# A change to a kernel

A Trainium2 kernel in raw Bass. Each change is traced through the code before it is run; then its result is given, and at the end why.

## The inputs

From the reference program:

~~~python
kernel_name = 'mk_adj_preln_d1_adj_r2_9347f2'
_drawn_inputs = setup_inputs
def setup_inputs(seed: int=0):
    np.random.seed(seed)
    _w = jnp.asarray
    def _rec_inputs():
        import jax
        import jax.numpy as jnp
        _gk = jax.random.key(seed)
        x = 7.22e-05 + 1 * jax.random.normal(jax.random.fold_in(_gk, 1), (32, 256, 512), jnp.float32)
        _a = jax.random.bernoulli(jax.random.fold_in(_gk, 2), 0.0078125, (32, 256, 256))
        _a = jnp.logical_or(_a, jnp.swapaxes(_a, -1, -2))
        _a = jnp.logical_or(_a, jnp.eye(256, dtype=bool))
        _af = _a.astype(jnp.float32)
        _af = _af * jax.random.uniform(jax.random.fold_in(_gk, 3), (32, 256, 256), jnp.float32, 0.05, 4.42607)
        adj = _af
        return (x, adj)
    x, adj = _rec_inputs()
    def _L0_gnn_setup():
        import jax, jax.numpy as jnp
        import numpy as np
        NUM_HEADS = 16
        key = jax.random.key(seed)
        ks = jax.random.split(key, 7)
        B, N, D = (16, 256, 512)
        return {'x': jax.random.normal(ks[0], (B, N, D), dtype=jnp.float32), 'spatial_encoding': jax.random.normal(ks[1], (B, N, N), dtype=jnp.float32), 'edge_encoding': jax.random.normal(ks[2], (B, N, N), dtype=jnp.float32), 'Wq': jax.random.normal(ks[3], (D, D), dtype=jnp.float32) * D ** (-0.5), 'Wk': jax.random.normal(ks[4], (D, D), dtype=jnp.float32) * D ** (-0.5), 'Wv': jax.random.normal(ks[5], (D, D), dtype=jnp.float32) * D ** (-0.5), 'Wo': jax.random.normal(ks[6], (D, D), dtype=jnp.float32) * D ** (-0.5)}
    _L0_gnn_all = _L0_gnn_setup()
    _L0_gnn_in = {k: v for k, v in _L0_gnn_all.items() if k in ('Wq', 'Wk', 'Wv', 'Wo')}
    del _L0_gnn_all
    return {'x': x, 'adj': adj, 'L0_gnn_Wq': _L0_gnn_in['Wq'], 'L0_gnn_Wk': _L0_gnn_in['Wk'], 'L0_gnn_Wv': _L0_gnn_in['Wv'], 'L0_gnn_Wo': _L0_gnn_in['Wo']}
def setup_inputs(seed=0):
    import zlib
    import numpy as np
    out = dict(_drawn_inputs(seed))
    spreads = {}
    factors = {'L0_gnn_Wq': 3.433, 'L0_gnn_Wk': 3.386}
    for name, (base, spread) in spreads.items():
        noise = np.random.default_rng([zlib.crc32(name.encode()), seed]).standard_normal(out[name].shape)
        drawn = base * np.exp(spread * noise) if base else spread * noise
        out[name] = jnp.asarray(drawn.astype(out[name].dtype))
    for name, factor in factors.items():
        out[name] = (out[name] * factor).astype(out[name].dtype)
    return out
~~~

## The kernel

This version passes the check below. Parts that the changes do not touch are left out, as marked.

~~~python
import concourse.bass as bass
from concourse import mybir
from contextlib import ExitStack
F32 = mybir.dt.float32
F16 = mybir.dt.float16
I32 = mybir.dt.int32
ACT = mybir.ActivationFunctionType
ALU = mybir.AluOpType
AX = mybir.AxisListType
NB, N, D, H = 32, 256, 512, 16
HD = D // H
P = 128
NU = N // P
NC = D // P
HC = P // HD
EPS = 1e-5
H_UP = 10
W_UP = 14
DOWN = 2.0 ** -19
UP = H_UP + W_UP - 19
K_UP = 16.0 * D ** -0.5
K_SUM_DOWN = 1.0 / N
Y_C = ()
YJ = HC - 1
X_BEFORE = [sum(not (c in Y_C and j == YJ) for c in range(NC) for j in range(HC) if HC * c + j < h) for h in range(H + 1)]
X_HEADS = X_BEFORE[H]
X_RING = 5
JOBS = ("q01", "q23", "k01", "k23", "v0", "v1", "o0", "o1")
NJ = len(JOBS)
class Slot:
    def __init__(self, i, off, prev, cur, nxt):
        self.i, self.off = i, off
        self.prev, self.cur, self.nxt = prev, cur, nxt
        self.first = i == 0 and off == -1 if isinstance(i, int) else False
    def batch(self, d):
        return 2 * self.i + (self.off + d)
    def par(self, d):
        return (self.off + d) % 2
    def half(self, d):
        return self.i + (self.off + d) // 2
    def has(self, d):
        return {-1: self.prev, 0: self.cur, 1: self.nxt}[d]
    def uses(self, j):
        return self.prev if j in (6, 7) else self.nxt
def emit(nc, x_d, adj_d, wq_d, wk_d, wv_d, wo_d, out_d):
# ... lines 46 to 49 left out
    with ctx:
        def sb(name, shape, dt=F32):
            return ctx.enter_context(nc.sbuf_tensor(name, shape, dt))
        def sem(name):
            return ctx.enter_context(nc.semaphore(name))
        ident = sb("ident", [P, P])
# ... lines 56 to 91 left out
        logits = sb("logits", [P, 4, NU, N])
        probs = sb("probs", [P, 4, NU, N])
        row_min = sb("row_min", [P, 2, NU, H])
        row_sum = sb("row_sum", [P, 2, NU, H])
# ... lines 96 to 99 left out
        norm_t = sb("norm_t", [P, N])
        o_norm = sb("o_norm", [P, 2, N])
        p16 = sb("p16", [P, 2, HC, 2, NU * N], F16)
        pt16 = sb("pt16", [P, 2, HC, 4 * NU, P], F16)
        o_hi = sb("o_hi", [P, 2, NC, N], F16)
        o_lo = sb("o_lo", [P, 2, NC, N], F16)
        ps = ctx.enter_context(nc.psum_tensor("ps", [P, 8, 512], F32))
        S_BANK, PV_BANK, PJ_BANK, AUX_BANK = 0, 4, 5, 7
        W_BANKS, TOP_COL = 4, P
        w_in = [sem(f"w_in{w}") for w in range(4)]
        x_in = [sem(f"x_in{i}") for i in range(X_RING)]
        adj_in = [sem(f"adj_in{i}") for i in range(2)]
        out_done = [sem(f"out_done{i}") for i in range(2)]
        consts_set = sem("consts_set")
        ident_set = sem("ident_set")
        consts_dve = sem("consts_dve")
        w_max_found = sem("w_max_found")
        ones_set = sem("ones_set")
        w_row_turned = sem("w_row_turned")
        w_row_max_found = sem("w_row_max_found")
        w_top_found = sem("w_top_found")
        scale_step = sem("scale_step")
        scales_ready = sem("scales_ready")
        wt_ready = sem("wt_ready")
        wt_hi_taken = sem("wt_hi_taken")
        wt_taken = sem("wt_taken")
# ... lines 126 to 138 left out
        scores_ready = sem("scores_ready")
        logits_ready = sem("logits_ready")
        probs_ready = sem("probs_ready")
        pv_done = sem("pv_done")
        p_hi = sem("p_hi")
        p_split = sem("p_split")
# ... lines 145 to 148 left out
        norm_ready = sem("norm_ready")
        norm_turned = sem("norm_turned")
        norm_taken = sem("norm_taken")
        o_ready = sem("o_ready")
        o_hi_ready = sem("o_hi_ready")
        o_split = sem("o_split")
        def need(eng, s, value):
            if isinstance(value, int) and value <= 0:
                return
            eng.wait_ge(s, value)
        def by_dma(h):
            return h % HC != YJ or h // HC not in Y_C
        def x_count(b, h):
            return X_HEADS * b + X_BEFORE[h]
        def turns_of(b, c, k):
            cs = [x for x in range(NC) if x % 2 == c % 2 and by_dma(HC * x + k)]
            return len(cs) * b + len([x for x in cs if x < c])
        AUX_USES = [("h", 0, 0), ("h", 0, 1)]
        for b in range(-1, NB + 1):
            slot_uses = [(0, ("y", b - 1, NC - 1)), (4, ("y", b, 0)), (8, ("y", b, 1)), (12, ("y", b, 2)),
                         (13, ("row", b + 1))]
            slot_uses += [(9, ("h", b + 2, 0)), (12, ("h", b + 2, 1))] if b < 0 else \
                         [(5, ("h", b + 2, 0)), (9, ("h", b + 2, 1))]
            for at, key in sorted(slot_uses):
                if 0 <= key[1] < NB and not (key[0] == "y" and key[2] not in Y_C):
                    AUX_USES.append(key)
        AUX_NO = {key: n for n, key in enumerate(AUX_USES)}
        def aux_before(*key):
            return AUX_NO[key]
        def aux_after(*key):
            return AUX_NO[key] + 1
        def pj_full_at(t, j):
            return NJ * t.batch(1) + (j + 1)
        def pj_taken_at(t, j):
            return (NJ // 2) * t.batch(1) + (j // 2 + 1)
        def full_step(t, j):
            if t.nxt:
                return 3 if j == 5 and not t.prev else 1
            return {6: 7, 7: 1}[j]
        def taken_step(t, j):
            if t.nxt:
                return 2 if j in (4, 5) and t.batch(1) < 2 else 1
            return 4
        def bank_free_at(t, j):
            return pj_taken_at(t, j) - (1 if t.nxt else 4)
        def head(t, s):
            d = s // H
            return (d, s % H) if t.has(d) else (None, None)
        def group(t, c):
            d = c // NC
            return (d, c % NC) if t.has(d) else (None, None)
        def residuals(t, s):
            if not t.nxt and s in (10, 12):
                return [(t.batch(-1), (s - 10) // 2)]
            if t.nxt and t.prev and s == 14:
                return [(t.batch(-1), 0)]
            if t is not tail and t.batch(-2) >= 0 and s == 0:
                return [(t.batch(-2), 1)]
            return []
        def later(t, d):
            return t.nxt and t.batch(d) < NB
        def turn_h_steps(t):
            return (9, 12) if t.first else (5, 9)
        def round_h_steps(t):
            return (9, 12) if t.first else (5, 9)
        def take_h_steps(t):
            return (9, 12) if t.first else (6, 11)
        WO_STEP = 11
        def job_at(t, s):
            if t.first and s >= H // 2:
                return s // 2 - 2 if s >= 12 else None
            if not t.nxt:
                return s // 2 + 2 if s in range(8, 12) else None
            return s // 2
        def v_steps(t):
            return ((14, 16) if t.first else (10, 12))
        first = Slot(0, -1, False, False, True)
        second = Slot(0, 0, False, True, True)
        def pair(i):
            a = Slot(i, 1, True, True, True)
            return a, Slot(i, 2, True, True, True)
        last = Slot(0, NB - 1, True, True, False)
        tail = Slot(0, NB, True, False, False)
        LOOPS = (NB - 2) // 2
        def run(eng, slot):
            slot(first)
            slot(second)
            for i in range(LOOPS):
                for t in pair(i):
                    slot(t)
            slot(last)
            slot(tail)
        block = ctx.enter_context(nc.Block())
        @block.sync
        def _(sp):
            def load_w(w, w_d):
                sp.dma_start(w_nat[:, w], w_d.rearrange("(o p) k -> p o k", p=P)).then_inc(w_in[w], 16)
            sp.dma_start(xs[:, 0], xv[0]).then_inc(x_in[0], 16)
            load_w(0, wq_d)
            load_w(1, wk_d)
            load_w(2, wv_d)
            sp.dma_start(xs[:, 1], xv[1]).then_inc(x_in[1], 16)
            sp.dma_start(adj_raw[:, 0], av[0]).then_inc(adj_in[0], 16)
            load_w(3, wo_d)
            def turn(t, s):
                d, h = head(t, s)
                if d is None or not by_dma(h):
                    return
                c, k = h // HC, h % HC
                sp.wait_ge(p_split, x_count(t.batch(d), h) + 1)
                need(sp, pv_done, NC * t.batch(d) + (c - 1))
                sp.dma_start_transpose(pt16[:, c % 2, k], p16[:, c % 2, k].rearrange("p l n -> p (l n)"))\
                  .then_inc(pt16_in[c % 2][k], 16)
            def slot(t):
                for s in range(H):
                    turn(t, s - 1)
                    if s == 0 and later(t, 2):
                        need(sp, adj_scaled, t.batch(1))
                        need(sp, adj_checked, t.batch(1))
# ... lines 268 to 276 left out
            for i in range(2):
                sp.wait_ge(out_done[i], 16 * NU * (NB // 2))
        @block.gpsimd
        def _(pool):
            g = nc.gpsimd
            g.memset(ident[:], 0.0).then_inc(consts_set, 1)
            g.memset(minus_half[:], -0.5).then_inc(consts_set, 1)
            pool.wait_ge(consts_set, 2)
            g.affine_select(out=ident[:], in_=ident[:], compare_op=ALU.not_equal, fill=1.0, base=0,
                            pattern=[[-1, P]], channel_multiplier=1).then_inc(ident_set, 1)
            pool.wait_ge(ident_set, 1)
            g.memset(ones_row[:], 1.0).then_inc(ones_set, 1)
            def layernorm(t, d):
                pool.wait_ge(ln_stats, NU * (t.batch(d) + 1))
                g.tensor_tensor(rstd[:], var_s[:], minus_half[:], ALU.pow).then_inc(rstd_ready, 1)
                pool.wait_ge(rstd_ready, t.batch(d) + 1)
                if d == 2:
                    pool.wait_ge(aux_full, aux_after("h", t.batch(1), 1))
                for u in range(NU):
                    g.tensor_scalar(xn[:, u, :], xs[:, t.batch(d) % X_RING, u, :], neg_mean[:, u:u + 1],
                                    rstd[:, u:u + 1], ALU.add, ALU.mult).then_inc(xn_ready, 1)
            layernorm(first, 1)
            def scale_adj(t):
                pool.wait_ge(adj_in[t.par(1)], 16 * t.half(1) + 16)
                need(pool, logits_ready, NU * H * t.batch(0))
                g.tensor_scalar(adj_s[:, t.par(1)], adj_raw[:, t.par(1)], adj_scale[:, 0:1], 1.0,
                                ALU.mult, ALU.mult).then_inc(adj_scaled, 1)
            def split_probs(t, s):
                d, h = head(t, s)
                if d is None or not by_dma(h):
                    return
                c, k = h // HC, h % HC
                pool.wait_ge(p_hi, x_count(t.batch(d), h) + 1)
                g.tensor_tensor(p16[:, c % 2, k, 1], probs[:, h % 4].rearrange("p u n -> p (u n)"),
                                p16[:, c % 2, k, 0], ALU.subtract).then_inc(p_split, 1)
            def spread_norm(t, d, c):
                pool.wait_ge(norm_step, 2 * (NC * t.batch(d) + c) + 2)
                need(pool, norm_turned, NC * t.batch(d) + (c - 1))
                wide = [P, NU, HC, HD]
                g.tensor_tensor(norm[:, c % 2].rearrange("p u (j d) -> p u j d", j=HC),
                                recip[:].unsqueeze(3).broadcast_to(wide), some[:].unsqueeze(3).broadcast_to(wide),
                                ALU.mult).then_inc(norm_ready, 1)
            def take_o(t, d, c):
                pool.wait_ge(o_ready, NC * t.batch(d) + (c + 1))
                if c == 0:
                    pool.wait_ge(pj_full, NJ * t.batch(d) + NJ)
                g.tensor_scalar(o_hi[:, t.par(d), c, :], o_norm[:, c % 2], 1.0, 1.0, ALU.mult, ALU.mult)\
                 .then_inc(o_hi_ready, 1)
                pool.wait_ge(o_hi_ready, NC * t.batch(d) + (c + 1))
                g.tensor_tensor(o_lo[:, t.par(d), c, :], o_norm[:, c % 2], o_hi[:, t.par(d), c, :],
                                ALU.subtract).then_inc(o_split, 1)
            def slot(t):
                if t.first:
                    pool.wait_ge(scales_ready, 2)
                for s in range(H):
                    if s == 0 and t.prev:
                        spread_norm(t, -1, NC - 1)
                    if s % 4 == 0 and s >= 4 and t.cur:
                        spread_norm(t, 0, s // 4 - 1)
                    if s in (3, 7) and t.prev:
                        take_o(t, -1, NC - 2 + s // 4)
                    if s in (11, 15) and t.cur:
                        take_o(t, 0, s // 4 - 2)
                    split_probs(t, s)
                    if s == 3 and later(t, 2):
                        layernorm(t, 2)
                    if s == 7 and t.nxt:
                        scale_adj(t)
                    if s == 11 and t.nxt:
                        pool.wait_ge(pj_hi, 4 * t.batch(1) + 4)
                        g.tensor_tensor(k_diag[:], k_sum[:].unsqueeze(2).broadcast_to([P, NC, HC]),
                                        head_mask[:].unsqueeze(1).broadcast_to([P, NC, HC]), ALU.mult)\
# ... lines 349 to 351 left out
        def _(act):
            a = nc.scalar
            def take_weights(w):
                act.wait_ge(scales_ready, w + 1)
                for kc in range(NC):
                    take_weight(w, kc, kc % W_BANKS)
            def take_weight(w, kc, bank):
                act.wait_ge(wt_ready, NC * w + kc + 1)
                a.activation(w_hi[:, w, kc, :], ps[:, bank, :], ACT.Copy, scale=w_scale[:, w:w + 1])\
                 .then_inc(wt_hi_taken, 1)
            def take_h(t, d, k, full):
                act.wait_ge(aux_full, full)
                a.activation(ht_hi[:, t.par(d), 2 * k:2 * k + 2, :],
                             ps[:, AUX_BANK, :].rearrange("p (c n) -> p c n", c=2), ACT.Relu)\
                 .then_inc(aux_hi, 1)
# ... lines 367 to 370 left out
            def exp_rows(t, s):
                d, h = head(t, s)
                if d is None:
                    return
                b, g = t.batch(d), h - HC
                if g < 0:
                    b, g = b - 1, g + H
                if b >= 0 and by_dma(g):
                    act.wait_ge(p_split, x_count(b, g) + 1)
                elif b >= 0:
                    act.wait_ge(aux_full, aux_after("y", b, g // HC))
                for u in range(NU):
                    act.wait_ge(logits_ready, NU * H * t.batch(d) + (NU * h + u + 1))
                    e = a.activation(probs[:, h % 4, u, :], logits[:, h % 4, u, :], ACT.Exp,
                                     bias=row_min[:, t.par(d), u, h:h + 1], scale=-1.0,
                                     accum_out=row_sum[:, t.par(d), u, h:h + 1])
                e.then_inc(probs_ready, 1)
            def round_probs(t, s):
                d, h = head(t, s)
                if d is None or not by_dma(h):
                    return
                c, k = h // HC, h % HC
                act.wait_ge(probs_ready, H * t.batch(d) + (h + 1))
                need(act, pt16_in[c % 2][k], 16 * turns_of(t.batch(d), c, k))
                a.activation(p16[:, c % 2, k, 0], probs[:, h % 4].rearrange("p u n -> p (u n)"), ACT.Copy)\
                 .then_inc(p_hi, 1)
            def take_q(t, g):
                act.wait_ge(pj_full, pj_full_at(t, g))
                if g == 0:
                    need(act, scores_ready, NC * t.batch(0))
                    if not t.first:
                        act.wait_ge(aux_full, aux_after("row", t.batch(0)))
                a.activation(q_hi[:, t.par(1), 2 * g:2 * g + 2, :],
                             ps[:, PJ_BANK + g, :].rearrange("p (c n) -> p c n", c=2), ACT.Copy,
                             scale=-DOWN).then_inc(pj_hi, 1)
            def take_k(t, g):
                act.wait_ge(pj_full, pj_full_at(t, 2 + g))
                for c in range(2):
                    e = a.activation(k_hi[:, t.par(1), 2 * g + c, :], ps[:, PJ_BANK + g, N * c:N * c + N], ACT.Copy,
                                     scale=DOWN, accum_out=k_sum[:, 2 * g + c:2 * g + c + 1])
                e.then_inc(pj_hi, 1)
            def take_v(t, d, u):
                act.wait_ge(pj_full, NJ * t.batch(d) + (5 + u))
                if u == 0:
                    need(act, pv_done, NC * t.batch(d - 1))
                a.activation(v_hi[:, t.par(d), u, :], ps[:, PJ_BANK + u, :], ACT.Copy, scale=DOWN)\
                 .then_inc(v_hi_ready, 1)
                if Y_C:
                    a.activation(v_y[:, t.par(d), u],
                                 ps[:, PJ_BANK + u, :].rearrange("p (c j d) -> p c j d", c=NC, j=HC)[:, :, YJ, :],
                                 ACT.Copy, scale=DOWN).then_inc(v_hi_ready, 1)
            def slot(t):
                for s in range(H):
                    if s == 0 and t is second:
                        take_v(t, 0, 1)
                    if s in v_steps(t) and t.nxt:
                        take_v(t, 1, v_steps(t).index(s))
                    if t.nxt:
                        if s in (2, 4):
                            take_q(t, s // 2 - 1)
                        if s in (6, 8):
                            take_k(t, s // 2 - 3)
                    if t.first and s == 8:
                        take_weights(2)
                    if t is second and s - 1 in range(WO_STEP, WO_STEP + NC):
                        kc = s - 1 - WO_STEP
                        take_weight(3, kc, PJ_BANK + kc % 2)
                    exp_rows(t, s + 2)
                    round_probs(t, s + 1)
                    if later(t, 2) and s in round_h_steps(t):
                        k = round_h_steps(t).index(s)
                        take_h(t, 2, k, aux_after("h", t.batch(2), k))
            run(act, slot)
        @block.vector
        def _(dve):
            v = nc.vector
            v.memset(w_up[:], 2.0 ** W_UP).then_inc(consts_dve, 1)
            v.memset(head_mask[:], 0.0).then_inc(consts_dve, 1)
            dve.wait_ge(consts_dve, 2)
            v.memset(w_up[:, 1:2], K_UP * 2.0 ** W_UP).then_inc(consts_dve, 1)
            for j in range(HC):
                v.memset(head_mask[HD * j:HD * j + HD, j:j + 1], K_SUM_DOWN).then_inc(consts_dve, 1)
            dve.wait_ge(consts_dve, 3 + HC)
            def ln_statistics(t, d, u):
                if u == 0:
                    dve.wait_ge(x_in[t.batch(d) % X_RING], 16 * (t.batch(d) // X_RING + 1))
                v.bn_stats(stats[:, u, :], xs[:, t.batch(d) % X_RING, u, :]).then_inc(stat_step, 1)
            def ln_mean_var(t, d):
                step = 2 * NU * t.batch(d)
                for u in range(NU):
                    dve.wait_ge(stat_step, step + (u + 1))
                    v.bn_aggr(mean_var[:, u, :], stats[:, u, :]).then_inc(stat_step, 1)
                dve.wait_ge(stat_step, step + 2 * NU)
                v.tensor_scalar(neg_mean[:], mean_var[:, :, 0], -1.0, None, ALU.mult).then_inc(ln_stats, 1)
                v.tensor_scalar(var_s[:], mean_var[:, :, 1], EPS, 2.0 ** (-2 * H_UP), ALU.add, ALU.mult)\
                 .then_inc(ln_stats, 1)
            def weight_max(w):
                dve.wait_ge(w_in[w], 16)
                v.tensor_reduce(out=w_max[:, w:w + 1], in_=w_nat[:, w].rearrange("p o k -> p (o k)"),
                                axis=AX.X, op=ALU.max, apply_absolute_value=True).then_inc(w_max_found, 1)
            def weight_row_max(w):
                dve.wait_ge(w_row_turned, w + 1)
                v.reduce_max(w_row_max[0:1, w:w + 1], ps[0:1, PV_BANK, 0:P], AX.X).then_inc(w_row_max_found, 1)
            def weight_scale(w):
                one, step = slice(w, w + 1), 3 * w
                dve.wait_ge(w_top_found, w + 1)
                v.tensor_scalar(w_top[:, one], ps[:, PV_BANK, TOP_COL + w:TOP_COL + w + 1],
                                2.0 ** (-20 if w < 2 else -60), None, ALU.max).then_inc(scale_step, 1)
                dve.wait_ge(scale_step, step + 1)
                v.tensor_scalar(w_pow[:, one].bitcast(I32), w_top[:, one].bitcast(I32), 0x7F800000, None,
# ... lines 481 to 494 left out
            def weight_rest(w):
                dve.wait_ge(scales_ready, w + 1)
                for kc in range(NC):
                    weight_chunk_rest(w, kc, kc % W_BANKS)
            def weight_chunk_rest(w, kc, bank):
                dve.wait_ge(wt_hi_taken, NC * w + kc + 1)
                v.scalar_tensor_tensor(out=w_lo[:, w, kc, :], in0=ps[:, bank, :],
                                       scalar=w_scale[:, w:w + 1], in1=w_hi[:, w, kc, :],
                                       op0=ALU.mult, op1=ALU.subtract).then_inc(wt_taken, 1)
            def take_h(t, d, k, n_hi):
                dve.wait_ge(aux_hi, n_hi)
                two = ps[:, AUX_BANK, :].rearrange("p (c n) -> p c n", c=2)
                v.scalar_tensor_tensor(out=ht_lo[:, t.par(d), 2 * k:2 * k + 2, :], in0=two, scalar=0.0,
                                       in1=ht_hi[:, t.par(d), 2 * k:2 * k + 2, :],
                                       op0=ALU.max, op1=ALU.subtract).then_inc(aux_taken, 1)
            for u in range(NU):
                ln_statistics(first, 1, u)
# ... lines 512 to 522 left out
            def logit_rows(t, c, first_unit, last_unit):
                d, c = group(t, c)
                if d is None:
                    return
                b = t.batch(d)
                if first_unit == 0:
                    dve.wait_ge(scores_ready, NC * b + (c + 1))
                    if c == 0:
                        dve.wait_ge(adj_scaled, b + 1)
                for n in range(first_unit, last_unit):
                    h, u = HC * c + n // NU, n % NU
                    need(dve, probs_ready, H * b + (h - 3))
                    v.tensor_tensor_reduce(out=logits[:, h % 4, u, :],
                                           in0=ps[:, S_BANK + h % HC, N * u:N * u + N],
                                           in1=adj_s[:, t.par(d), u, :], scale=sigma[:, 0:1], scalar=3e38,
                                           op0=ALU.add, op1=ALU.min,
                                           accum_out=row_min[:, t.par(d), u, h:h + 1]).then_inc(logits_ready, 1)
            def invert(t, d, c):
                if c == 0:
                    dve.wait_ge(rows_tested, 2 * (t.batch(d) + 1))
                dve.wait_ge(probs_ready, H * t.batch(d) + HC * (c + 1))
                need(dve, norm_ready, NC * t.batch(d) + c)
                hs = slice(HC * c, HC * c + HC)
                v.reciprocal(recip[:], row_sum[:, t.par(d), :, hs]).then_inc(norm_step, 1)
                v.scalar_tensor_tensor(out=some[:], in0=row_min[:, t.par(d), :, hs], scalar=0.0,
                                       in1=some_qk[:, t.par(d), :, hs], op0=ALU.not_equal, op1=ALU.max)\
                 .then_inc(norm_step, 1)
            def take_o(t, d, c):
                dve.wait_ge(norm_taken, NC * t.batch(d) + (c + 1))
                dve.wait_ge(pv_done, NC * t.batch(d) + (c + 1))
                need(dve, o_split, NC * t.batch(d) + (c - 1))
                v.tensor_tensor(o_norm[:, c % 2], ps[:, PV_BANK, 0:N], norm_t[:], ALU.mult)\
                 .then_inc(o_ready, 1)
            def take_norm(t, d, c):
                dve.wait_ge(norm_turned, NC * t.batch(d) + (c + 1))
                need(dve, o_ready, NC * t.batch(d) + c)
                v.tensor_copy(norm_t[:], ps[:, PV_BANK, N:2 * N]).then_inc(norm_taken, 1)
            def take_probs_t(t, d, c):
                if c not in Y_C:
                    return
                dve.wait_ge(aux_full, aux_after("y", t.batch(d), c))
                need(dve, pv_done, NC * t.batch(d) + (c - 1))
                v.tensor_copy(probs_t[:, c % 2], ps[:, AUX_BANK, :].rearrange("p (m n) -> p m n", m=NU))\
                 .then_inc(aux_taken, 1)
            def take_v(t, d, u):
                dve.wait_ge(v_hi_ready, (2 if Y_C else 1) * (NU * t.batch(d) + u + 1))
                v.scalar_tensor_tensor(out=v_lo[:, t.par(d), u, :], in0=ps[:, PJ_BANK + u, :], scalar=DOWN,
                                       in1=v_hi[:, t.par(d), u, :], op0=ALU.mult, op1=ALU.subtract)\
                 .then_inc(pj_taken[u], 2 if t.batch(d) < 2 else 1)
            def take_qk(t, j):
                dve.wait_ge(pj_hi, 4 * t.batch(1) + (j + 1))
                g = j % 2
                hi, lo = (q_hi, q_lo) if j < 2 else (k_hi, k_lo)
                v.scalar_tensor_tensor(out=lo[:, t.par(1), 2 * g:2 * g + 2, :].rearrange("p c n -> p (c n)"),
                                       in0=ps[:, PJ_BANK + g, :], scalar=-DOWN if j < 2 else DOWN,
                                       in1=hi[:, t.par(1), 2 * g:2 * g + 2, :].rearrange("p c n -> p (c n)"),
                                       op0=ALU.mult, op1=ALU.subtract).then_inc(pj_taken[g], taken_step(t, j))
            def check_adj(t):
                dve.wait_ge(adj_in[t.par(1)], 16 * t.half(1) + 16)
                v.tensor_reduce(out=adj_max[:, t.par(1), :], in_=adj_raw[:, t.par(1)], axis=AX.X, op=ALU.max,
                                apply_absolute_value=True).then_inc(adj_checked, 1)
            def test_rows(t):
                dve.wait_ge(aux_full, aux_after("row", t.batch(1)))
                dve.wait_ge(adj_checked, t.batch(1) + 1)
                v.scalar_tensor_tensor(out=some_qk[:, t.par(1)],
                                       in0=ps[:, AUX_BANK, 0:NU * H].rearrange("p (u h) -> p u h", u=NU),
                                       scalar=0.0,
                                       in1=adj_max[:, t.par(1), :].unsqueeze(2).broadcast_to([P, NU, H]),
                                       op0=ALU.not_equal, op1=ALU.max).then_inc(rows_tested, 1)
                dve.wait_ge(rows_tested, 2 * t.batch(1) + 1)
                dve.sem_inc(aux_taken, 1)
                v.tensor_scalar(some_qk[:, t.par(1)], some_qk[:, t.par(1)], 0.0, None, ALU.not_equal)\
                 .then_inc(rows_tested, 1)
            def residual(b, u):
                dve.wait_ge(pj_full, NJ * (b + 2) + (7 + u))
                v.scalar_tensor_tensor(out=xs[:, b % X_RING, u, :], in0=ps[:, PJ_BANK + u, :],
                                       scalar=out_scale[:, 0:1], in1=xs[:, b % X_RING, u, :],
                                       op0=ALU.mult, op1=ALU.add)\
                 .then_inc(pj_taken[u], 4 if b >= NB - 2 else 1)
            LOGITS = {1: (0, 3), 2: (3, 6), 3: (6, 8)}
            def slot(t):
                for s in range(H):
                    if s in (0, 4) and t.prev:
                        take_norm(t, -1, NC - 2 + s // 4)
                    if s % 4 == 0 and s >= 8 and t.cur:
                        take_norm(t, 0, s // 4 - 2)
                    if s in (2, 6) and t.prev:
                        take_o(t, -1, NC - 2 + s // 4)
                    if s % 4 == 2 and s >= 10 and t.cur:
                        take_o(t, 0, s // 4 - 2)
                    for b, u in residuals(t, s):
                        residual(b, u)
                    if s == 1 and t is second:
                        take_v(t, 0, 1)
                    if s - 1 in v_steps(t) and t.nxt:
                        take_v(t, 1, v_steps(t).index(s - 1))
                    if s in (3, 5, 7, 9) and t.nxt:
                        take_qk(t, (s - 3) // 2)
                    if s % 4 == 3 and t.cur:
                        invert(t, 0, s // 4)
                    if s % 4:
                        logit_rows(t, (s + 3) // 4, *LOGITS[s % 4])
                    if later(t, 2):
                        if s == (5 if t.first else 0):
                            for u in range(NU):
                                ln_statistics(t, 2, u)
                        if s == (5 if t.first else 2):
                            ln_mean_var(t, 2)
                        if s in take_h_steps(t):
                            k = take_h_steps(t).index(s)
                            take_h(t, 2, k, 2 * t.batch(2) + (k + 1))
                    if t.nxt:
                        if s == (10 if t.first else 4):
                            check_adj(t)
                        if s == 15:
                            test_rows(t)
                    if s == 0 and t.prev:
                        take_probs_t(t, -1, NC - 1)
                    if s % 4 == 0 and s >= 4 and t.cur:
                        take_probs_t(t, 0, s // 4 - 1)
                    if t.first:
# ... lines 644 to 649 left out
                        if s == 8:
                            weight_rest(2)
                    if t is second:
                        if s - 1 in range(WO_STEP, WO_STEP + NC):
                            kc = s - 1 - WO_STEP
# ... lines 655 to 657 left out
        def _(pe):
            mm, tr = nc.tensor.matmul, nc.tensor.transpose
            pe.wait_ge(ident_set, 1)
            def turn_h(t, d, k):
                pe.wait_ge(xn_ready, NU * (t.batch(d) + 1))
                need(pe, aux_taken, aux_before("h", t.batch(d), k))
                for c in range(2):
                    for u in range(NU):
                        m = tr(ps[:, AUX_BANK, N * c + P * u:N * c + P * u + P],
                               xn[:, u, P * (2 * k + c):P * (2 * k + c) + P], ident[:])
                m.then_inc(aux_full, 1)
            def turn_weights(w, chunks=range(NC)):
                pe.wait_ge(w_in[w], 16)
                for kc in chunks:
                    n = NC * w + kc
                    need(pe, wt_taken, n - (W_BANKS - 1))
                    for o in range(NC):
                        m = tr(ps[:, n % W_BANKS, P * o:P * o + P], w_nat[:, w, o, P * kc:P * kc + P], ident[:])
                    m.then_inc(wt_ready, 1)
            def turn_max(w):
                pe.wait_ge(w_max_found, w + 1)
                need(pe, scale_step, 3 * w)
                tr(ps[0:1, PV_BANK, 0:P], w_max[:, w:w + 1], ident[:]).then_inc(w_row_turned, 1)
            def spread_max(w):
                pe.wait_ge(ones_set, 1)
                pe.wait_ge(w_row_max_found, w + 1)
                mm(ps[:, PV_BANK, TOP_COL + w:TOP_COL + w + 1], ones_row[:], w_row_max[0:1, w:w + 1],
                   start=True, stop=True).then_inc(w_top_found, 1)
            def turn_last_weights(kc):
                if kc < 2:
                    pe.wait_ge(pj_taken[kc], bank_free_at(second, 6 + kc))
                else:
                    pe.wait_ge(wt_taken, NC * 3 + kc - 1)
                for o in range(NC):
                    m = tr(ps[:, PJ_BANK + kc % 2, P * o:P * o + P], w_nat[:, 3, o, P * kc:P * kc + P], ident[:])
                m.then_inc(wt_ready, 1)
# ... lines 694 to 702 left out
            THREE = ((0, 0), (0, 1), (1, 0))
            W = (w_hi, w_lo)
            HT = (ht_hi, ht_lo)
            O = (o_hi, o_lo)
            def part_products(t, j):
# ... lines 708 to 717 left out
                elif j >= 6:
                    steps = [(c, a, b) for c in range(NC) for a, b in THREE]
                    for i, (c, a, b) in enumerate(steps):
                        out.append((ps[:, PJ_BANK + g, :], O[a][:, t.par(-1), c, P * g:P * g + P],
                                    W[b][:, 3, c, :], i == 0, i == len(steps) - 1))
                else:
                    steps = [(kc, a, b) for kc in range(NC) for a, b in THREE]
                    for i, (kc, a, b) in enumerate(steps):
                        out.append((ps[:, PJ_BANK + g, :], HT[a][:, t.par(1), kc, P * g:P * g + P],
                                    W[b][:, 2, kc, :], i == 0, i == len(steps) - 1))
                return out
            def project_last(t, d, c):
                pe.wait_ge(o_split, NC * t.batch(d) + (c + 1))
                for u in range(NU):
                    if c == 0:
                        pe.wait_ge(pj_taken[u], bank_free_at(tail, 6 + u))
                    for k, (a, b) in enumerate(THREE):
                        m = mm(ps[:, PJ_BANK + u, :], O[a][:, t.par(d), c, P * u:P * u + P], W[b][:, 3, c, :],
                               start=(c == 0 and k == 0), stop=(c == NC - 1 and k == len(THREE) - 1))
                    if c == NC - 1:
                        m.then_inc(pj_full, full_step(tail, 6 + u))
            def project(t, s):
                j, part = job_at(t, s), s % 2
                if j is None or not t.uses(j) or t is tail:
                    return
                if part == 0:
# ... lines 744 to 746 left out
                    if j == 6:
                        pe.wait_ge(o_split, NC * t.batch(0))
                    if t.first and j in (0, 2, 4):
                        pe.wait_ge(wt_taken, NC * (1 + {0: 0, 2: 1, 4: 2}[j]))
# ... lines 751 to 758 left out
            def scores(t, c):
                d, c = group(t, c)
                if d is None:
                    return
                b = t.batch(d)
                if c == 0:
                    for g in range(2):
                        pe.wait_ge(pj_taken[g], (NJ // 2) * b + 2)
                need(pe, logits_ready, NU * (H * b + HC * c))
                Q, K = (q_hi, q_lo), (k_hi, k_lo)
                for u in range(NU):
                    for i, (x, y) in enumerate(THREE):
                        for j in range(HC):
                            m = mm(ps[:, S_BANK + j, N * u:N * u + N],
                                   Q[x][HD * j:HD * j + HD, t.par(d), c, P * u:P * u + P],
                                   K[y][HD * j:HD * j + HD, t.par(d), c, :], start=(i == 0), stop=(i == 2))
                m.then_inc(scores_ready, 1)
            def turn_probs(t, d, c):
                if c not in Y_C:
                    return
                b = t.batch(d)
                pe.wait_ge(probs_ready, H * b + (HC * c + YJ + 1))
                pe.wait_ge(aux_taken, aux_before("y", b, c))
                for mh in range(NU):
                    for u in range(NU):
                        m = tr(ps[:, AUX_BANK, N * mh + P * u:N * mh + P * u + P],
                               probs[:, YJ, u, P * mh:P * mh + P], ident[:])
                m.then_inc(aux_full, 1)
            def turn_norm(t, d, c):
                pe.wait_ge(norm_ready, NC * t.batch(d) + (c + 1))
                need(pe, o_ready, NC * t.batch(d) + c)
                if t is second and c == 0:
                    pe.wait_ge(scale_step, 3 * 3 + 1)
                for u in range(NU):
                    m = tr(ps[:, PV_BANK, N + P * u:N + P * u + P],
                           norm[:, c % 2, u, :], ident[:])
                m.then_inc(norm_turned, 1)
            def values(t, d, c):
                for k in range(HC):
                    if by_dma(HC * c + k):
                        pe.wait_ge(pt16_in[c % 2][k], 16 * (turns_of(t.batch(d), c, k) + 1))
                pe.wait_ge(norm_taken, NC * t.batch(d) + (c + 1))
                if c in Y_C:
                    pe.wait_ge(aux_taken, aux_after("y", t.batch(d), c))
                if c == 0:
                    for u in range(NU):
                        pe.wait_ge(pj_taken[u], (NJ // 2) * t.batch(d) + 3)
                for mh in range(NU):
                    for j in range(HC):
                        o = ps[HD * j:HD * j + HD, PV_BANK, 0:N]
                        h = HC * c + j
                        if not by_dma(h):
                            m = mm(o, v_y[:, t.par(d), mh, c, :], probs_t[:, c % 2, mh, :],
                                   start=(mh == 0), stop=(mh == NU - 1))
                            continue
                        for i, (a, b) in enumerate(THREE):
                            m = mm(o, (v_hi, v_lo)[a][:, t.par(d), mh, HD * h:HD * h + HD],
                                   pt16[:, c % 2, j, 2 * NU * b + mh:2 * NU * b + mh + NU + 1:NU, :],
                                   start=(mh == 0 and i == 0), stop=(mh == NU - 1 and i == len(THREE) - 1))
                m.then_inc(pv_done, 1)
            def row_test(t):
                pe.wait_ge(k_diag_ready, t.batch(1) + 1)
                pe.wait_ge(aux_taken, aux_before("row", t.batch(1)))
                for u in range(NU):
                    for c in range(NC):
                        m = mm(ps[:, AUX_BANK, H * u + HC * c:H * u + HC * c + HC],
                               q_hi[:, t.par(1), c, P * u:P * u + P], k_diag[:, c, :], start=True, stop=True)
                m.then_inc(aux_full, 1)
            def slot(t):
                for s in range(H):
# ... lines 829 to 835 left out
                    if t.first and s == 12:
                        pe.wait_ge(wt_taken, 3 * NC)
                    if s == 0 and t.prev:
                        turn_probs(t, -1, NC - 1)
                    if s % 4 == 0 and s >= 4 and t.cur:
                        turn_probs(t, 0, s // 4 - 1)
                    if s == 3 and t.prev:
                        turn_norm(t, -1, NC - 1)
                    if t.cur and s >= 4 and s % 4 == 3:
                        turn_norm(t, 0, s // 4 - 1)
                    if later(t, 2) and s in turn_h_steps(t):
                        turn_h(t, 2, turn_h_steps(t).index(s))
                    project(t, s)
                    if s % 4 == 0:
                        scores(t, s // 4 + 1)
                    if s in (0, 4) and t.prev:
                        values(t, -1, NC - 2 + s // 4)
                    if t.cur and s >= 8 and s % 4 == 0:
                        values(t, 0, s // 4 - 2)
                    if t.nxt and s == 13:
                        row_test(t)
                    if t is second and s in range(WO_STEP, WO_STEP + NC):
                        turn_last_weights(s - WO_STEP)
                    if t is last and s == 14:
                        project_last(t, 0, 0)
                    if t is tail and s in (0, 4, 5):
                        project_last(t, -1, (1, 2, 3)[s and s - 3])
            run(pe, slot)
_INS = ["x", "adj", "L0_gnn_Wq", "L0_gnn_Wk", "L0_gnn_Wv", "L0_gnn_Wo"]
def kernel(**inputs):
    import numpy as _np
    import concourse.bacc as _bacc
    from concourse import mybir as _mybir
    from concourse.bass_utils import run_bass_kernel_spmd as _run
    nc = _bacc.Bacc("TRN2", target_bir_lowering=False, num_devices=1)
    arrays, args = {}, []
    for name in _INS:
        a = _np.ascontiguousarray(inputs[name])
        arrays[f"in_{name}"] = a
        args.append(nc.dram_tensor(f"in_{name}", a.shape, _mybir.dt.from_np(a.dtype), kind="ExternalInput").ap())
    out = nc.dram_tensor("out_0", inputs["x"].shape, _mybir.dt.float32, kind="ExternalOutput").ap()
# ... lines 877 to 879 left out
~~~

## The check

Each version is built for the chip and then run in the instruction-level simulator with its race detector on. The run must end, and the outputs must be finite and agree with the reference within bounds. A version can fail by a data race, a semaphore race, a deadlock, NaN or inf, wrong values, a read of memory that it has not written, or a refusal by the build. The simulator fills memory that was never written with NaN and refuses most reads of bytes that still belong to an earlier tile. The race detector takes semaphore waits and drains, with what follows from them, as order. Queue order serves between TensorE's matmuls and transposes, except in the row-tile case below; on another engine it does not order a compute instruction's write after an earlier compute instruction's read, whatever the distance. It also counts as data races, when nothing orders them, two engines on one PSUM bank and 32-partition quadrant, reads included; two matmuls from different row tiles of one tiling mode into one bank and quadrant; and two Pool instructions in which different Q7 cores both read or both write the same 16 partitions, the cores being counted from each operand's start partition. A wait on an engine's compute instruction covers its earlier compute instructions. Most reads of SBUF or PSUM bytes last written under another tensor's name are refused, padding included.

## Change 1, to the kernel above

~~~diff
--- before.py
+++ after.py
@@ -110,6 +110,12 @@
         x_in = [sem(f"x_in{i}") for i in range(X_RING)]
         adj_in = [sem(f"adj_in{i}") for i in range(2)]
         out_done = [sem(f"out_done{i}") for i in range(2)]
+        last_turned = sem("last_turned")
+        last_hi = sem("last_hi")
+        last_hi_act = sem("last_hi_act")
+        last_o_hi = sem("last_o_hi")
+        last_o_split = sem("last_o_split")
+        last_split = sem("last_split")
         consts_set = sem("consts_set")
         ident_set = sem("ident_set")
         consts_dve = sem("consts_dve")
@@ -158,6 +164,8 @@
             eng.wait_ge(s, value)
         def by_dma(h):
             return h % HC != YJ or h // HC not in Y_C
+        def by_pe(b, h):
+            return b == NB - 1 and h >= H - HC
         def x_count(b, h):
             return X_HEADS * b + X_BEFORE[h]
         def turns_of(b, c, k):
@@ -252,7 +260,7 @@
             load_w(3, wo_d)
             def turn(t, s):
                 d, h = head(t, s)
-                if d is None or not by_dma(h):
+                if d is None or not by_dma(h) or by_pe(t.batch(d), h):
                     return
                 c, k = h // HC, h % HC
                 sp.wait_ge(p_split, x_count(t.batch(d), h) + 1)
@@ -303,7 +311,7 @@
                                 ALU.mult, ALU.mult).then_inc(adj_scaled, 1)
             def split_probs(t, s):
                 d, h = head(t, s)
-                if d is None or not by_dma(h):
+                if d is None or not by_dma(h) or by_pe(t.batch(d), h):
                     return
                 c, k = h // HC, h % HC
                 pool.wait_ge(p_hi, x_count(t.batch(d), h) + 1)
@@ -333,7 +341,7 @@
                         spread_norm(t, -1, NC - 1)
                     if s % 4 == 0 and s >= 4 and t.cur:
                         spread_norm(t, 0, s // 4 - 1)
-                    if s in (3, 7) and t.prev:
+                    if s in (3, 7) and t.prev and not (t is tail and s == 7):
                         take_o(t, -1, NC - 2 + s // 4)
                     if s in (11, 15) and t.cur:
                         take_o(t, 0, s // 4 - 2)
@@ -387,13 +395,21 @@
                 e.then_inc(probs_ready, 1)
             def round_probs(t, s):
                 d, h = head(t, s)
-                if d is None or not by_dma(h):
+                if d is None or not by_dma(h) or by_pe(t.batch(d), h):
                     return
                 c, k = h // HC, h % HC
                 act.wait_ge(probs_ready, H * t.batch(d) + (h + 1))
                 need(act, pt16_in[c % 2][k], 16 * turns_of(t.batch(d), c, k))
                 a.activation(p16[:, c % 2, k, 0], probs[:, h % 4].rearrange("p u n -> p (u n)"), ACT.Copy)\
                  .then_inc(p_hi, 1)
+            def round_last(j):
+                act.wait_ge(last_turned, j + 1)
+                a.activation(pt16[:, 1, j, 0:2 * NU, :], ps[:, S_BANK + j, :].rearrange("p (l n) -> p l n", l=2 * NU),
+                             ACT.Copy).then_inc(last_hi_act, 1)
+            def round_last_o():
+                act.wait_ge(o_ready, NC * NB)
+                a.activation(o_hi[:, (NB - 1) % 2, NC - 1, :], o_norm[:, (NC - 1) % 2], ACT.Copy)\
+                 .then_inc(last_o_hi, 1)
             def take_q(t, g):
                 act.wait_ge(pj_full, pj_full_at(t, g))
                 if g == 0:
@@ -437,6 +453,10 @@
                         take_weight(3, kc, PJ_BANK + kc % 2)
                     exp_rows(t, s + 2)
                     round_probs(t, s + 1)
+                    if t is last and s in (14, 15):
+                        round_last(s - 12)
+                    if t is tail and s == 6:
+                        round_last_o()
                     if later(t, 2) and s in round_h_steps(t):
                         k = round_h_steps(t).index(s)
                         take_h(t, 2, k, aux_after("h", t.batch(2), k))
@@ -553,6 +573,23 @@
                 need(dve, o_split, NC * t.batch(d) + (c - 1))
                 v.tensor_tensor(o_norm[:, c % 2], ps[:, PV_BANK, 0:N], norm_t[:], ALU.mult)\
                  .then_inc(o_ready, 1)
+            def round_last(j):
+                dve.wait_ge(last_turned, j + 1)
+                dve.wait_ge(pv_done, NC * (NB - 1) + 2)
+                v.tensor_copy(pt16[:, 1, j, 0:2 * NU, :], ps[:, S_BANK + j, :].rearrange("p (l n) -> p l n", l=2 * NU))\
+                 .then_inc(last_hi, 1)
+            def rest_last(j):
+                if j < 2:
+                    dve.wait_ge(last_hi, j + 1)
+                else:
+                    dve.wait_ge(last_hi_act, j - 1)
+                v.tensor_tensor(pt16[:, 1, j, 2 * NU:4 * NU, :],
+                                ps[:, S_BANK + j, :].rearrange("p (l n) -> p l n", l=2 * NU),
+                                pt16[:, 1, j, 0:2 * NU, :], ALU.subtract).then_inc(last_split, 1)
+            def rest_last_o():
+                dve.wait_ge(last_o_hi, 1)
+                v.tensor_tensor(o_lo[:, (NB - 1) % 2, NC - 1, :], o_norm[:, (NC - 1) % 2],
+                                o_hi[:, (NB - 1) % 2, NC - 1, :], ALU.subtract).then_inc(last_o_split, 1)
             def take_norm(t, d, c):
                 dve.wait_ge(norm_turned, NC * t.batch(d) + (c + 1))
                 need(dve, o_ready, NC * t.batch(d) + c)
@@ -620,6 +657,12 @@
                         take_qk(t, (s - 3) // 2)
                     if s % 4 == 3 and t.cur:
                         invert(t, 0, s // 4)
+                    if t is last and s >= 12:
+                        if s < 14:
+                            round_last(s - 12)
+                        rest_last(s - 12)
+                    if t is tail and s == 6:
+                        rest_last_o()
                     if s % 4:
                         logit_rows(t, (s + 3) // 4, *LOGITS[s % 4])
                     if later(t, 2):
@@ -727,7 +770,10 @@
                                     W[b][:, 2, kc, :], i == 0, i == len(steps) - 1))
                 return out
             def project_last(t, d, c):
-                pe.wait_ge(o_split, NC * t.batch(d) + (c + 1))
+                if c < NC - 1:
+                    pe.wait_ge(o_split, NC * t.batch(d) + (c + 1))
+                else:
+                    pe.wait_ge(last_o_split, 1)
                 for u in range(NU):
                     if c == 0:
                         pe.wait_ge(pj_taken[u], bank_free_at(tail, 6 + u))
@@ -784,6 +830,14 @@
                         m = tr(ps[:, AUX_BANK, N * mh + P * u:N * mh + P * u + P],
                                probs[:, YJ, u, P * mh:P * mh + P], ident[:])
                 m.then_inc(aux_full, 1)
+            def turn_last_probs(j):
+                pe.wait_ge(logits_ready, NU * H * NB)
+                pe.wait_ge(probs_ready, H * NB - HC + j + 1)
+                for u in range(NU):
+                    for mh in range(NU):
+                        m = tr(ps[:, S_BANK + j, P * (2 * u + mh):P * (2 * u + mh) + P],
+                               probs[:, j, u, P * mh:P * mh + P], ident[:])
+                m.then_inc(last_turned, 1)
             def turn_norm(t, d, c):
                 pe.wait_ge(norm_ready, NC * t.batch(d) + (c + 1))
                 need(pe, o_ready, NC * t.batch(d) + c)
@@ -794,8 +848,10 @@
                            norm[:, c % 2, u, :], ident[:])
                 m.then_inc(norm_turned, 1)
             def values(t, d, c):
+                if by_pe(t.batch(d), HC * c):
+                    pe.wait_ge(last_split, HC)
                 for k in range(HC):
-                    if by_dma(HC * c + k):
+                    if by_dma(HC * c + k) and not by_pe(t.batch(d), HC * c + k):
                         pe.wait_ge(pt16_in[c % 2][k], 16 * (turns_of(t.batch(d), c, k) + 1))
                 pe.wait_ge(norm_taken, NC * t.batch(d) + (c + 1))
                 if c in Y_C:
@@ -856,6 +912,8 @@
                         row_test(t)
                     if t is second and s in range(WO_STEP, WO_STEP + NC):
                         turn_last_weights(s - WO_STEP)
+                    if t is last and s >= 12:
+                        turn_last_probs(s - 12)
                     if t is last and s == 14:
                         project_last(t, 0, 0)
                     if t is tail and s in (0, 4, 5):
~~~

### Trace

1. The diff in order.
- Six semaphores are added: `last_turned`, `last_hi`, `last_hi_act`, `last_o_hi`, `last_o_split`, `last_split`.
- `by_pe(b, h)` is true for b=31, h=12..15.
- SP `turn`, Pool `split_probs` and ACT `round_probs` skip those heads.
- Pool skips `take_o` at tail s=7 (c=3).
- ACT gains `round_last(2)` and `round_last(3)` at last s=14,15 (PSUM banks 2,3 to pt16[:,1,2..3]), and `round_last_o` at tail s=6 (o_hi[1,3]).
- DVE gains `round_last(0)` and `round_last(1)`, `rest_last(0..3)` and `rest_last_o`.
- PE gains `turn_last_probs(0..3)` into banks 0..3. `values` and `project_last` change their waits.

2. Counters that lose increments. Could some wait still ask for p_hi, p_split, pt16_in or o_split past the new end? `exp_rows` asks for p_split of head h-4. In batch 31 that reaches at most g=11, which is not by_pe. `values` with b=31, c=1 asks for pt16_in at 16*(2*31+0+1)=1008, given by the c=1 turn; c=3 is exempt. o_split now ends at 127. DVE `take_o` at c=3 needs 4*31+2=126, `project_last(2)` needs 127, and `project` in last needs 124. No printed wait needs 128.

3. Bank reuse by `turn_last_probs(j)`. Banks 0..3 held the c=3 scores. `pe.wait_ge(logits_ready, NU * H * NB)` asks for 1024. DVE reads the c=3 logits at last s=9,10,11, units 0..7, giving 2*(16*31+16)=1024. All readers are finished, and their own scores_ready wait means the row-tiled scores finished too. At s=13 the logit group is d=1, which is None, so nobody reads these banks as scores again.

4. Source probs. Head 12+j is in slot j. The wait is 512-4+j+1: 509 for j=0, 512 for j=3. Exp of head 12 makes probs_ready 16*31+13=509. The increment sits on the u=1 ACTIVATE, which covers u=0. No later exp overwrites, since s+2=16 gives d=1, None.

5. Layout. The DMA path turned columns (l, n) with n=256u+128mh, so block m=4l+2u+mh. PE writes column block `P * (2 * u + mh)`; hi goes to blocks 0:4 and the remainder to 4:8. `values` reads 4b+mh and 4b+mh+2, thus u=0 and u=1. For mh=1, b=1 that is 5 and 7. Bank width 512 = 4*128 matches the rearrange. The transpose is fp32 to fp32, as the PSUM page of the Trainium skill requires: a transpose keeps its input dtype.

6. Does pt16[:,1,j] get overwritten while c=1 is still reading it? DVE waits for `pv_done, NC * (NB - 1) + 2` = 126, which is values c=1. ACT has no such wait for j=2,3. It waits for last_turned 3 or 4, though, and those PE transposes are queued after values(last,0,1), issued at PE s=12 before `turn_last_probs(0)`. The tensor-engine page of the skill states that matmuls complete in program order, and a wait covers earlier instructions. The DMA writes of c=1 were themselves waited for by that `values`. Closed.

7. Bank collisions. DVE touches bank 0 after last_turned 1 and bank 1 after 2, while PE goes on to other banks. ACT reads bank 2 after 3; DVE reads bank 2 only after last_hi_act 1, while ACT may be on bank 3. DVE reads bank 3 after last_hi_act 2. `rest_last(j)` for j=0,1 waits last_hi j+1, so DVE's own write-then-read is covered. No pair meets in a bank.

8. Deadlock around last s=12..15.
- PE s=12: values c=1 needs norm_taken 126, from DVE `take_norm` at the start of its s=12; that needs norm_turned from PE s=11. DVE residual(30,1) needs pj_full 264: j=6 adds 7 and j=7 adds 1 to 256, both by PE s=11. Then DVE waits for last_turned 1, on PE s=12.
- s=14: PE turns j=2 before `project_last(0)`. ACT rounds it, and DVE, having issued `take_o` c=1, subtracts. `project_last(0)` needs o_split 125 (Pool s=11) and pj_taken 132, from residual(30,u), done by DVE s=12.
- s=15: PE `turn_norm(2)` needs norm_ready 127 (Pool s=12) and o_ready 126 (DVE s=14). Then it turns j=3, with exp of head 15 at ACT s=13. DVE `invert(3)` needs probs_ready 512 and norm_ready 127, then `rest_last(3)` follows ACT. No cycle.

9. Tail. PE s=0 runs values c=2, DVE takes it at s=2, Pool `take_o` c=2 at s=3 gives o_split 127. Pool spread_norm c=3 at s=0 needs norm_turned 127 (PE last s=15); PE turn_norm c=3 at s=3 needs o_ready 127; DVE take_norm at s=4 gives norm_taken 128. PE values c=3 at s=4 waits last_split 4, already reachable from last. DVE `take_o` c=3 at s=6 raises o_ready to 128; ACT `round_last_o` follows; `rest_last_o` is issued after `take_o` on DVE and waits last_o_hi 1. PE c=3 at s=5 waits last_o_split 1. The chain runs through.

10. Ownership of o_hi[:,1,3] and o_lo[:,1,3]. Their previous content is batch 29, written by Pool and read by PE in the slot with batch(-1)=29, long before values c=3 of batch 31. ACT's o_ready 128 rests on DVE's pv_done 128, which covers those PE reads; those reads had waited o_split for Pool's writes. DVE holds the same order. Pool's last writes are to c=2, other bytes. o_norm[:,1] has no later writer, and c=1's Pool readers are covered by o_split 126.

11. Removed waits in `values`. The pt16_in wait for c=3 is replaced by last_split 4, whose increments follow both DVE's and ACT's hi writes (the latter via last_hi_act). The PV bank is still guarded by norm_taken 128 and by o_ready 127 in `turn_norm`.

12. Operand legality and semaphores. DVE subtractions take one PSUM input and one SBUF fp16 input, or two SBUF inputs both starting at partition 0. Outputs go to SBUF. Pool gains no PSUM access. Each new semaphore has a single incrementing engine. Six more names keep the printed total well under 256. Lines of `kernel`, `part_products`, `slot` and `weight_scale` that are left out decide nothing found here.

13. Weighing: no fault stands. The riskiest new access is ACT's write of pt16[:,1,2] without its own pv_done wait, closed by `act.wait_ge(last_turned, j + 1)` behind values c=1 on PE. The forecast is a pass.

Verdict before the run: it passes the check (chance of passing: 92 in 100).

### Result

The version passed the check. It also gave the right result on a Trainium2 chip.

## Why change 1 passed

A near version failed with a semaphore race:

~~~text
SemaphoreRace: Activation (I-8932) increments semaphore 165:o_hi_ready from 127 to 128 and is not ordered after Pool (I-4150)'s wait for it >= 127, which can be met by Pool (I-4148) (incremented it to 127) and also by this update: on hardware the wait may pass after either.
~~~

From that version to this one:

~~~diff
--- before.py
+++ after.py
@@ -114,4 +114,6 @@
         last_hi = sem("last_hi")
         last_hi_act = sem("last_hi_act")
+        last_o_hi = sem("last_o_hi")
+        last_o_split = sem("last_o_split")
         last_split = sem("last_split")
         consts_set = sem("consts_set")
@@ -408,5 +410,5 @@
                 act.wait_ge(o_ready, NC * NB)
                 a.activation(o_hi[:, (NB - 1) % 2, NC - 1, :], o_norm[:, (NC - 1) % 2], ACT.Copy)\
-                 .then_inc(o_hi_ready, 1)
+                 .then_inc(last_o_hi, 1)
             def take_q(t, g):
                 act.wait_ge(pj_full, pj_full_at(t, g))
@@ -586,7 +588,7 @@
                                 pt16[:, 1, j, 0:2 * NU, :], ALU.subtract).then_inc(last_split, 1)
             def rest_last_o():
-                dve.wait_ge(o_hi_ready, NC * NB)
+                dve.wait_ge(last_o_hi, 1)
                 v.tensor_tensor(o_lo[:, (NB - 1) % 2, NC - 1, :], o_norm[:, (NC - 1) % 2],
-                                o_hi[:, (NB - 1) % 2, NC - 1, :], ALU.subtract).then_inc(o_split, 1)
+                                o_hi[:, (NB - 1) % 2, NC - 1, :], ALU.subtract).then_inc(last_o_split, 1)
             def take_norm(t, d, c):
                 dve.wait_ge(norm_turned, NC * t.batch(d) + (c + 1))
@@ -769,5 +771,8 @@
                 return out
             def project_last(t, d, c):
-                pe.wait_ge(o_split, NC * t.batch(d) + (c + 1))
+                if c < NC - 1:
+                    pe.wait_ge(o_split, NC * t.batch(d) + (c + 1))
+                else:
+                    pe.wait_ge(last_o_split, 1)
                 for u in range(NU):
                     if c == 0:
~~~

The place most easily broken is the tail, where ACT and DVE take over Pool's last split. In the near version, ACT's `round_last_o` raised `o_hi_ready` from 127 to 128. Pool's c=2 `take_o` waits for that semaphore at >= 127, after its own write to `o_hi`. The message says that this wait can be met by Pool's increment or by ACT's.

ACT waits only for `o_ready` 128. That follows DVE's c=3 `take_o`, whose Pool-side wait is `o_split` 126, and PE's c=3 `values`. PE issues `values` at tail s=4 before `project_last(2)`, the wait for `o_split` 127. So nothing on ACT's path follows Pool's increment to 127 or its wait for 127.

This version uses `.then_inc(last_o_hi, 1)` and `dve.wait_ge(last_o_hi, 1)`, so only Pool raises `o_hi_ready`, in its own order. `last_o_split` likewise keeps DVE's increment off `o_split`, on which PE waits for 127; that second race is likely, not shown by the message.

The deciding rule comes from the check and the message: an increment by another engine that can also meet an earlier wait must be ordered after that wait, or after the increments that the wait counts. The data are kept right by `o_ready` 128, `last_o_hi` 1 and `last_o_split` 1. The chip run of this version was right; the near version on a chip is not run.

The trace in hindsight. The forecast was right. Step 12 touches the deciding point, "Each new semaphore has a single incrementing engine", but does not ask what sharing `o_hi_ready` or `o_split` would have done. Step 10 orders the bytes, and steps 6 and 7 order the pt16 and bank accesses.

Step 9 is false where it says "Pool spread_norm c=3 at s=0 needs norm_turned 127 (PE last s=15)". The code gives `NC * t.batch(d) + (c - 1)` = 4*31+2 = 126, met by the c=1 `turn_norm` at last s=11. The chain still runs.

The pass settles the deadlock doubts of steps 8 and 9 for this program.

To carry over. When the last piece of work moves to another engine, check for each semaphore that the new engine would raise whether its increment is ordered after every earlier wait which it could also meet, or after the increments that such a wait counts. Here separate semaphores removed the question.
